# Pre-normalised 16-head graph attention with adjacency bias and residual

A Trainium2 kernel in raw Bass, and a series of changes to it. Each change is traced through the code, then its result is given.

For each of 16 samples the kernel normalises x, forms q, k and v from high and low float32r parts, and runs 64 units, each one head and one tile of 128 rows, through scores, softmax, transpose and the product with v. Each engine has its own instruction stream, and TensorE, VectorE and ScalarE walk the same 64 slots per sample: TensorE makes scores and transposes, VectorE adds adj and finds the row maximum, ScalarE takes exponentials, GpSimd makes the low parts of h and of the attention output and spreads the reciprocals, and the sync engine issues the DMAs. The transpose of unit u runs in slot u + LAG, with LAG = 3, and the output projection and residual of one sample run inside the next (the last sample's at its own end and in a drain). Counting semaphores order the engines; some hazards carry no wait of their own and rest on a count that a neighbouring instruction already awaited.

## The reference

~~~python
import numpy as np
import jax
import jax.numpy as jnp
def _softmax(x, axis=-1):
    return jax.nn.softmax(x, axis=axis)
def _gelu(x):
    return jax.nn.gelu(x, approximate=True)
def _silu(x):
    return jax.nn.silu(x)
def _sigmoid(x):
    return jax.nn.sigmoid(x)
def _layernorm(x, axis=-1, eps=1e-05):
    m = jnp.mean(x, axis=axis, keepdims=True)
    v = jnp.var(x, axis=axis, keepdims=True)
    return (x - m) / jnp.sqrt(v + eps)
def _scatter_add(tgt, idx, src, axis=0):
    return tgt.at[idx].add(src)
def _segment_sum(src, seg, n):
    return jax.ops.segment_sum(src, seg, n)
kernel_name = 'mk_adj_preln_d1_adj_r2_1c4a02'
def setup_inputs(seed: int=0):
    np.random.seed(seed)
    _w = jnp.asarray
    def _rec_inputs():
        import jax
        import jax.numpy as jnp
        _gk = jax.random.key(seed)
        x = 7.22e-05 + 1 * jax.random.normal(jax.random.fold_in(_gk, 1), (16, 512, 512), jnp.float32)
        _a = jax.random.bernoulli(jax.random.fold_in(_gk, 2), 0.03125, (16, 512, 512))
        _a = jnp.logical_or(_a, jnp.swapaxes(_a, -1, -2))
        _a = jnp.logical_or(_a, jnp.eye(512, dtype=bool))
        _af = _a.astype(jnp.float32)
        _af = _af * jax.random.uniform(jax.random.fold_in(_gk, 3), (16, 512, 512), jnp.float32, 0.05, 4.42607)
        adj = _af
        return (x, adj)
    x, adj = _rec_inputs()
    def _L0_gnn_setup():
        import jax, jax.numpy as jnp
        import numpy as np
        NUM_HEADS = 16
        key = jax.random.key(seed)
        ks = jax.random.split(key, 7)
        B, N, D = (16, 256, 512)
        return {'x': jax.random.normal(ks[0], (B, N, D), dtype=jnp.float32), 'spatial_encoding': jax.random.normal(ks[1], (B, N, N), dtype=jnp.float32), 'edge_encoding': jax.random.normal(ks[2], (B, N, N), dtype=jnp.float32), 'Wq': jax.random.normal(ks[3], (D, D), dtype=jnp.float32) * D ** (-0.5), 'Wk': jax.random.normal(ks[4], (D, D), dtype=jnp.float32) * D ** (-0.5), 'Wv': jax.random.normal(ks[5], (D, D), dtype=jnp.float32) * D ** (-0.5), 'Wo': jax.random.normal(ks[6], (D, D), dtype=jnp.float32) * D ** (-0.5)}
    _L0_gnn_all = _L0_gnn_setup()
    _L0_gnn_in = {k: v for k, v in _L0_gnn_all.items() if k in ('Wq', 'Wk', 'Wv', 'Wo')}
    del _L0_gnn_all
    return {'x': x, 'adj': adj, 'L0_gnn_Wq': _L0_gnn_in['Wq'], 'L0_gnn_Wk': _L0_gnn_in['Wk'], 'L0_gnn_Wv': _L0_gnn_in['Wv'], 'L0_gnn_Wo': _L0_gnn_in['Wo']}
def reference(x, adj, L0_gnn_Wq, L0_gnn_Wk, L0_gnn_Wv, L0_gnn_Wo):
    import jax
    import jax.numpy as jnp
    def _L0_gnn_ref(x, spatial_encoding, edge_encoding, Wq, Wk, Wv, Wo):
        import jax, jax.numpy as jnp
        import numpy as np
        NUM_HEADS = 16
        B, N, D = x.shape
        H = NUM_HEADS
        hd = D // H
        scale = D ** (-0.5)
        def split_heads(t):
            return t.reshape(B, N, H, hd).transpose(0, 2, 1, 3)
        q = split_heads(x @ Wq.T)
        k = split_heads(x @ Wk.T)
        v = split_heads(x @ Wv.T)
        bias = (spatial_encoding + edge_encoding)[:, None]
        a = jnp.einsum('bhnd,bhmd->bhnm', q, k) * scale + bias
        row_nonzero = jnp.any(a != 0, axis=-1, keepdims=True)
        a = jnp.where(row_nonzero, a, -jnp.inf)
        p = jax.nn.softmax(a, axis=-1)
        p = jnp.where(jnp.isnan(p), 0.0, p)
        o = jnp.einsum('bhnm,bhmd->bhnd', p, v)
        o = o.transpose(0, 2, 1, 3).reshape(B, N, D)
        return o @ Wo.T
    h = jnp.maximum(_layernorm(x, axis=-1), 0.0)
    x = x + _L0_gnn_ref(h, adj, adj, L0_gnn_Wq, L0_gnn_Wk, L0_gnn_Wv, L0_gnn_Wo)
    return x
_drawn_inputs = setup_inputs
def setup_inputs(seed=0):
    import zlib
    import numpy as np
    out = dict(_drawn_inputs(seed))
    spreads = {}
    factors = {'L0_gnn_Wq': 3.249, 'L0_gnn_Wk': 3.203}
    for name, (base, spread) in spreads.items():
        noise = np.random.default_rng([zlib.crc32(name.encode()), seed]).standard_normal(out[name].shape)
        drawn = base * np.exp(spread * noise) if base else spread * noise
        out[name] = jnp.asarray(drawn.astype(out[name].dtype))
    for name, factor in factors.items():
        out[name] = (out[name] * factor).astype(out[name].dtype)
    return out
~~~

## The kernel

This version passes the check below.

~~~python
from contextlib import ExitStack
import concourse.bass as bass
from concourse import mybir
ALU = mybir.AluOpType
ACT = mybir.ActivationFunctionType
F32 = mybir.dt.float32
F32R = mybir.dt.float32r
P = 128
HEADS = 16
EPS = 1e-5
LAG = 3
RING = 4
QK_PLAN = {(1, "q"): ((0, 1, 2, 3), 3, 4), (1, "k"): ((4, 5, 6, 7), 7, 8),
           (2, "k"): ((11, 12, 13), 15, 16), (2, "q"): ((14, 15, 16), 16, 18),
           (3, "q"): ((28, 29, 30), 30, 32), (3, "k"): ((31, 32, 33), 33, 34),
           (0, "q"): ((40, 41, 42), 42, 43), (0, "k"): ((43, 44, 45, 46), 46, 47)}
O_PLAN = (((8, 9, 10), 11), ((17, 18, 19), 20), ((20, 21, 22, 23), 24), ((24, 25, 26, 27), 30))
LAST_O_EARLY = ((57, 58, 59), (60, 61, 62), (0, 1, 2), (5, 6, 7))
LAST_O = (8, 9, 10, 11)
STATS_PLAN = (25, 26, 27, 28)
AGGREGATE_SLOT = 29
NORMALISE_PLAN = (31, 32, 33, 34)
HT_SLOT = 35
ROUND_O_PLAN = (28, 40, 56, 8)
V_PLAN = ((47, 4), (51, 4), (55, 4), (59, 4))
V_COPY_PLAN = (53, 55, 59)
MOVE_V_SLOT = 7
def graph_attention(nc, x, adj, wq_t, wk_t, wv_t, wo_t, out):
    B, N, D = x.shape
    HD = D // HEADS
    NT = N // P
    KT = D // P
    PER = P // HD
    CHUNKS = HEADS // PER
    UNITS = HEADS * NT
    CU = UNITS // CHUNKS
    GROUPS = UNITS // PER
    PAIRS = GROUPS // 2
    HALF_SCALE = 0.5 * float(D) ** -0.5
    STACK_DMAS = 3 * PER
    assert (N, D, HD, NT, KT, PER, CHUNKS, CU) == (512, 512, 32, 4, 4, 4, 4, 16)
    with ExitStack() as ctx:
        def sb(name, shape, dt=F32):
            return ctx.enter_context(nc.sbuf_tensor(name, shape, dt))
        def ps(name, shape):
            return ctx.enter_context(nc.psum_tensor(name, shape, F32))
        def sem(name):
            return ctx.enter_context(nc.semaphore(name))
        w_hi = {k: sb(f"w{k}_hi", [P, KT, D], F32R) for k in "qkvo"}
        w_lo = {k: sb(f"w{k}_lo", [P, KT, D], F32R) for k in "qkvo"}
        qk_stack = [sb(f"qk_stack{i}", [3 * HD, 2, PER, N], F32R) for i in range(2)]
        q_stack = [stack[:, 0] for stack in qk_stack]
        k_stack = [stack[:, 1] for stack in qk_stack]
        qk_parts = sb("qk_parts", [P, 4, N], F32R)
        q_lo, q_hi, k_hi, k_lo = (qk_parts[:, i, :] for i in range(4))
        hT_hi = sb("hT_hi", [P, KT, N], F32R)
        hT_lo = sb("hT_lo", [P, KT, N], F32R)
        rows = sb("rows", [P, NT, D])
        adj_sb = sb("adj_sb", [P, NT, N])
        v_sb = sb("v_sb", [P, NT, D])
        v_side = sb("v_side", [P, NT, P])
        ring = sb("ring", [P, RING, N])
        pT = sb("pT", [P, 4, PER, N])
        oT = sb("oT", [P, N])
        oT_hi = sb("oT_hi", [P, CHUNKS, N], F32R)
        oT_lo = sb("oT_lo", [P, CHUNKS, N], F32R)
        ident = sb("ident", [P, P])
        stats = sb("stats", [P, NT, 6])
        mean_var = sb("mean_var", [P, NT, 2])
        var_eps = sb("var_eps", [P, NT])
        rstd = sb("rstd", [P, NT])
        shift = sb("shift", [P, NT])
        consts = sb("consts", [P, 3, NT])
        neg_max = sb("neg_max", [P, UNITS])
        row_sum = sb("row_sum", [P, UNITS])
        r_small = sb("r_small", [P, 4, CU])
        shared = sb("shared", [P, N])
        r_row = shared[:, :].rearrange("p (u d) -> p u d", d=HD)
        hT_full = shared
        stage = pT
        s_ps = ps("s_ps", [P, 2, N])
        t_ps = ps("t_ps", [P, 2, N])
        o_ps = ps("o_ps", [P, N])
        proj_ps = ps("proj_ps", [P, 2, N])
        r_ps = ps("r_ps", [P, N])
        ident_ready = sem("ident_ready")
        consts_ready = sem("consts_ready")
        w_in = [sem(f"w_in{i}") for i in range(4)]
        w_hi_done = {k: sem(f"w{k}_hi_done") for k in "qkvo"}
        w_lo_done = {k: sem(f"w{k}_lo_done") for k in "qkvo"}
        x_in = [sem(f"x_in{nt}") for nt in range(NT)]
        adj_in = [sem(f"adj_in{nt}") for nt in range(NT)]
        stats_done = sem("stats_done")
        aggr_done = sem("aggr_done")
        rstd_done = sem("rstd_done")
        h_done = sem("h_done")
        hT_made = sem("hT_made")
        hT_hi_done = sem("hT_hi_done")
        hT_full_done = sem("hT_full_done")
        hT_lo_done = sem("hT_lo_done")
        q_made = sem("q_made")
        k_made = sem("k_made")
        q_hi_done = sem("q_hi_done")
        k_hi_done = sem("k_hi_done")
        q_lo_done = sem("q_lo_done")
        k_lo_done = sem("k_lo_done")
        stack_in = sem("stack_in")
        v_made = sem("v_made")
        v_copied = sem("v_copied")
        v_moved = sem("v_moved")
        scores = sem("scores")
        neg_a = sem("neg_a")
        probs = sem("probs")
        probs_T = sem("probs_T")
        pT_copied = sem("pT_copied")
        pv = sem("pv")
        r_step = sem("r_step")
        r_done = sem("r_done")
        r_T = sem("r_T")
        r_copied = sem("r_copied")
        oT_done = sem("oT_done")
        oT_hi_done = sem("oT_hi_done")
        oT_lo_done = sem("oT_lo_done")
        o_made = sem("o_made")
        out_done = sem("out_done")
        resid_in = [sem(f"resid_in{nt}") for nt in range(NT)]
        stored = [sem(f"stored{nt}") for nt in range(NT)]
        x_t = x.rearrange("b (t p) d -> b p t d", p=P)
        adj_t = adj.rearrange("b (t p) m -> b p t m", p=P)
        out_t = out.rearrange("b (t p) d -> b p t d", p=P)
        def f(ap):
            return ap.bitcast(F32)
        def last_sample(b):
            return isinstance(b, int) and b == B - 1
        def o_bank(b, nt):
            return (proj_ps, s_ps)[nt // 2][:, nt % 2, :] if last_sample(b) else proj_ps[:, nt % 2, :]
        def o_tile(b, nt):
            if nt < (3 if last_sample(b) else 2):
                return rows[:, nt, :]
            return v_side[:, :, :].rearrange("p t d -> p (t d)")
        def unit(u):
            c, rest = divmod(u % UNITS, CU)
            nt, j = divmod(rest, PER)
            return c, nt, j
        def samples(eng, body):
            body(0, first=True)
            with eng.Fori(1, B - 1) as b:
                body(b)
            body(B - 1, last=True)
            body(B, drain=True)
        block = ctx.enter_context(nc.Block())
        @block.sync
        def _(sp):
            def load_x(b, nt):
                sp.dma_start(rows[:, nt, :], x_t[b][:, nt, :]).then_inc(x_in[nt], 16)
            def load_adj(b, nt):
                if not (isinstance(b, int) and b == 0):
                    sp.wait_ge(neg_a, b * UNITS + ((nt + 1) * PER - CU))
                sp.dma_start(adj_sb[:, nt, :], adj_t[b][:, nt, :]).then_inc(adj_in[nt], 16)
            def fill_stack(b, c):
                n = b * CHUNKS + (c + 1)
                sp.wait_ge(q_lo_done, n)
                sp.wait_ge(k_lo_done, n)
                for row, parts in enumerate((slice(1, 3), slice(0, 3, 2), slice(1, 4, 2))):
                    for j in range(PER):
                        sp.dma_start(f(qk_stack[c % 2][row * HD:(row + 1) * HD, :, j, :]),
                                     f(qk_parts[j * HD:(j + 1) * HD, parts, :])).then_inc(stack_in, 16)
            def load_residual(b, nt):
                sp.dma_start(o_tile(b, nt), x_t[b][:, nt, :]).then_inc(resid_in[nt], 16)
            def store(b, nt):
                sp.wait_ge(out_done, b * NT + (nt + 1))
                sp.dma_start(out_t[b][:, nt, :], o_tile(b, nt)).then_inc(stored[nt], 16)
            def body(b, first=False, last=False, drain=False):
                if drain:
                    for nt in range(NT):
                        sp.wait_ge(stored[nt], (b - 1) * 16)
                        load_residual(b - 1, nt)
                    for nt in range(NT):
                        store(b - 1, nt)
                    return
                sp.wait_ge(hT_made, b * KT + KT)
                if not first:
                    load_residual(b - 1, 0)
                    load_residual(b - 1, 1)
                fill_stack(b, 1)
                if not first:
                    store(b - 1, 0)
                    load_residual(b - 1, 2)
                fill_stack(b, 2)
                if not first:
                    store(b - 1, 1)
                for nt in range(NT):
                    if nt < 2 and not first:
                        sp.wait_ge(stored[nt], b * 16)
                    if not last:
                        load_x(b + 1, nt)
                if not first:
                    store(b - 1, 2)
                    sp.wait_ge(stored[2], b * 16)
                    load_residual(b - 1, 3)
                    store(b - 1, 3)
                fill_stack(b, 3)
                if not last:
                    fill_stack(b + 1, 0)
                    for nt in range(NT):
                        load_adj(b + 1, nt)
            for nt in range(NT):
                load_x(0, nt)
            for n, w in enumerate((wq_t, wk_t, wv_t, wo_t)):
                sp.dma_start(stage[:, n], w.rearrange("(t p) n -> p t n", p=P)).then_inc(w_in[n], 16)
            for nt in range(NT):
                load_adj(0, nt)
            fill_stack(0, 0)
            samples(sp, body)
            for nt in range(NT):
                sp.wait_ge(stored[nt], B * 16)
        @block.tensor
        def _(pe):
            def split_product(out_ps, pairs, part, parts, wait=None):
                steps = [(l, r) for lhs, rhs in pairs for l, r in ((lhs[0], rhs[0]), (lhs[1], rhs[0]), (lhs[0], rhs[1]))]
                assert len(steps) % parts == 0
                share = len(steps) // parts
                if wait:
                    done, base = wait
                    pe.wait_ge(done, base + (((part + 1) * share - 1) // 3 + 1))
                for i in range(part * share, (part + 1) * share):
                    mm = nc.tensor.matmul(out_ps, steps[i][0], steps[i][1], start=(i == 0), stop=(i == len(steps) - 1))
                return mm if part == parts - 1 else None
            def qk(b, c, which, part, parts):
                bank = "qk".index(which)
                if part == 0:
                    if isinstance(b, int) and b == 0 and c == 0:
                        pe.wait_ge(hT_lo_done, KT - 1 + bank)
                        pe.wait_ge(w_lo_done[which], 1)
                    elif c == 0:
                        pe.wait_ge(hT_full_done, b * KT + (bank - 1))
                    elif c == 1:
                        pe.wait_ge(v_copied, b * (2 * NT) + 2 * (NT - 1 + bank))
                    elif (c, which) == (2, "k") or isinstance(b, int) and b == 0:
                        pe.wait_ge((q_lo_done, k_lo_done)[bank], b * CHUNKS + c)
                    else:
                        tile = {(2, "q"): 0, (3, "q"): 2, (3, "k"): 3}[c, which]
                        pe.wait_ge(out_done, b * NT + (tile + 1 - NT))
                cols = slice(c * P, (c + 1) * P)
                mm = split_product(proj_ps[:, bank, :],
                                   [((w_hi[which][:, k, cols], w_lo[which][:, k, cols]), (hT_hi[:, k, :], hT_lo[:, k, :]))
                                    for k in range(KT)], part, parts, (hT_lo_done, b * KT) if c == 0 else None)
                if mm:
                    mm.then_inc((q_made, k_made)[bank], 1)
            def v_rows(b, nt, part, parts):
                if part == 0:
                    if nt < 2:
                        pe.wait_ge((q_lo_done, k_lo_done)[nt], b * CHUNKS + 1)
                    else:
                        pe.wait_ge(v_copied, b * (2 * NT) + 2 * (nt - 1))
                rows = slice(nt * P, (nt + 1) * P)
                mm = split_product(proj_ps[:, nt % 2, :],
                                   [((hT_hi[:, k, rows], hT_lo[:, k, rows]), (w_hi["v"][:, k, :], w_lo["v"][:, k, :]))
                                    for k in range(KT)], part, parts)
                if mm:
                    mm.then_inc(v_made, 1)
            def o_rows(b, nt, part, parts):
                if part == 0:
                    if last_sample(b):
                        if nt < 2:
                            pe.wait_ge((q_lo_done, k_lo_done)[nt], B * CHUNKS)
                        else:
                            pe.wait_ge(neg_a, B * UNITS + (nt - NT + 1))
                    elif nt == 3:
                        pe.wait_ge(out_done, b * NT + 2)
                    else:
                        pe.wait_ge((q_lo_done, k_lo_done)[nt % 2], b * CHUNKS + (CHUNKS + (2, 3, 3)[nt]))
                rows = slice(nt * P, (nt + 1) * P)
                mm = split_product(o_bank(b, nt),
                                   [((oT_hi[:, k, rows], oT_lo[:, k, rows]), (w_hi["o"][:, k, :], w_lo["o"][:, k, :]))
                                    for k in range(KT)], part, parts, (oT_lo_done, b * CHUNKS) if nt == 0 else None)
                if mm:
                    mm.then_inc(o_made, 1)
            def transpose_h(b, k):
                if k == 0:
                    pe.wait_ge(h_done, b * NT + NT)
                if isinstance(b, int) and b == 0:
                    if k > 1:
                        pe.wait_ge(hT_lo_done, k - 1)
                elif k < 2:
                    pe.wait_ge((q_lo_done, k_lo_done)[k], b * CHUNKS)
                else:
                    pe.wait_ge(hT_full_done, b * KT + (k - 1 - KT))
                for nt in range(NT):
                    mm = nc.tensor.transpose(proj_ps[:, k % 2, nt * P:(nt + 1) * P], rows[:, nt, k * P:(k + 1) * P],
                                             ident[:, :])
                mm.then_inc(hT_made, 1)
            def make_scores(b, u):
                c, nt, j = unit(u)
                if u % CU == 0:
                    pe.wait_ge(stack_in, b * (CHUNKS * STACK_DMAS * 16) + (u // CU + 1) * STACK_DMAS * 16)
                if not (isinstance(b, int) and b * UNITS + u < 2):
                    pe.wait_ge(neg_a, b * UNITS + (u - 1))
                nc.tensor.matmul(s_ps[:, u % 2, :], q_stack[c % 2][:, j, nt * P:(nt + 1) * P], k_stack[c % 2][:, j, :],
                                 start=True, stop=True).then_inc(scores, 1)
            def transpose_probs(b, u):
                pe.wait_ge(probs, b * UNITS + (u + 1))
                if not (isinstance(b, int) and b * UNITS + u < 2):
                    pe.wait_ge(pT_copied, b * UNITS + (u - 1))
                for m in range(NT):
                    mm = nc.tensor.transpose(t_ps[:, u % 2, m * P:(m + 1) * P], ring[:, u % RING, m * P:(m + 1) * P],
                                             ident[:, :])
                mm.then_inc(probs_T, 1)
            def spread_r(b, c):
                pe.wait_ge(r_done, b * CHUNKS + (c + 1))
                if not (isinstance(b, int) and b == 0 and c == 0):
                    pe.wait_ge(r_copied, b * CHUNKS + c)
                for nt in range(NT):
                    mm = nc.tensor.transpose(r_ps[:, nt * P:(nt + 1) * P],
                                             r_row[:, nt * PER:(nt + 1) * PER, :].rearrange("p j d -> p (j d)"),
                                             ident[:, :])
                mm.then_inc(r_T, 1)
            def weigh_v(b, p, part):
                c, half = divmod(p % PAIRS, 2)
                if part == 0:
                    pe.wait_ge(pT_copied, b * UNITS + (p + 1) * 2 * PER)
                    if half == 0 and not (isinstance(b, int) and b == 0 and p == 0):
                        pe.wait_ge(oT_done, b * CHUNKS + c)
                    if c == CHUNKS - 1 and half == 0:
                        pe.wait_ge(v_moved, b + 1)
                g = 2 * p % 4
                for m in (2 * part, 2 * part + 1):
                    for j in range(PER):
                        h = c * PER + j
                        mm = nc.tensor.matmul(o_ps[j * HD:(j + 1) * HD, half * 2 * P:(half + 1) * 2 * P],
                                              v_sb[:, m, h * HD:(h + 1) * HD], pT[:, g:g + 2, j, m * P:(m + 1) * P],
                                              start=(m == 0), stop=(m == NT - 1), skip_group_check=True)
                if part == 1:
                    mm.then_inc(pv, 1)
            def body(b, first=False, last=False, drain=False):
                for u in range(UNITS if not drain else LAST_O[-1] + 1):
                    t = u % CU
                    if not drain and not (last and u == UNITS - 1):
                        make_scores(b, u + 1)
                    if not (first and u < LAG) and not (drain and u >= LAG):
                        transpose_probs(b, u - LAG)
                    if t == 3 and not (first and u < CU):
                        spread_r(b if u > CU else b - 1, (u // CU - 1) % CHUNKS)
                    if u % 8 in (3, 4) and not (first and u < 11) and not (drain and u > 4):
                        weigh_v(b, (u - 11) // 8, u % 8 - 3)
                    if not drain:
                        for (c, which), (slots, _, _) in QK_PLAN.items():
                            if u in slots and not (last and c == 0):
                                qk(b if c else b + 1, c, which, slots.index(u), len(slots))
                        for nt in range(NT):
                            slots, _ = O_PLAN[nt]
                            if u in slots and not first:
                                o_rows(b - 1, nt, slots.index(u), len(slots))
                            if u in LAST_O_EARLY[nt] and last and nt < 2:
                                o_rows(b, nt, LAST_O_EARLY[nt].index(u), KT)
                    else:
                        for nt in range(NT):
                            if u in LAST_O_EARLY[nt] and nt > 1:
                                o_rows(b - 1, nt, LAST_O_EARLY[nt].index(u), KT)
                            if u == LAST_O[nt]:
                                o_rows(b - 1, nt, KT - 1, KT)
                    if not last and not drain:
                        if HT_SLOT <= u < HT_SLOT + KT:
                            transpose_h(b + 1, u - HT_SLOT)
                        for nt, (start, slots) in enumerate(V_PLAN):
                            if start <= u < start + slots:
                                v_rows(b + 1, nt, u - start, slots)
                    if first and u == UNITS - 1:
                        pe.wait_ge(w_lo_done["o"], 1)
            pe.wait_ge(ident_ready, 2)
            for k in range(KT):
                transpose_h(0, k)
            for which in "qk":
                for part in range(4):
                    qk(0, 0, which, part, 4)
            pe.wait_ge(w_lo_done["v"], 1)
            for nt in range(NT):
                for part in range(2):
                    v_rows(0, nt, part, 2)
            make_scores(0, 0)
            samples(pe, body)
        @block.vector
        def _(dve):
            def split_w(n):
                k = "qkvo"[n]
                dve.wait_ge(w_hi_done[k], 1)
                nc.vector.tensor_tensor(w_lo[k][:, :, :], stage[:, n], f(w_hi[k][:, :, :]),
                                        ALU.subtract).then_inc(w_lo_done[k], 1)
            def split_first_hT(k):
                dve.wait_ge(hT_hi_done, k + 1)
                nc.vector.scalar_tensor_tensor(out=hT_lo[:, k, :], in0=proj_ps[:, k % 2, :], scalar=0.0,
                                               in1=f(hT_hi[:, k, :]), op0=ALU.max,
                                               op1=ALU.subtract).then_inc(hT_lo_done, 1)
            def copy_pT(b, u):
                c, nt, j = unit(u)
                g = u // PER
                dve.wait_ge(probs_T, b * UNITS + (u + 1))
                if j == 0 and isinstance(b, int) and b * GROUPS + g == 3:
                    dve.wait_ge(w_lo_done["o"], 1)
                if j == 0 and not (isinstance(b, int) and b * GROUPS + g < 4):
                    dve.wait_ge(pv, b * PAIRS + (g - 2) // 2)
                nc.vector.tensor_copy(pT[:, g % 4, j, :], t_ps[:, u % 2, :]).then_inc(pT_copied, 1)
            def add_adj_and_max(b, u, wait):
                if wait:
                    dve.wait_ge(scores, b * UNITS + (u + 1))
                nc.vector.tensor_tensor_reduce(ring[:, u % RING, :], s_ps[:, u % 2, :], adj_sb[:, unit(u)[1], :], -2.0, 3e38,
                                               ALU.add, ALU.min, neg_max[:, u:u + 1]).then_inc(neg_a, 1)
            def row_stats(b, nt):
                dve.wait_ge(x_in[nt], b * 16 + 16)
                nc.vector.bn_stats(stats[:, nt, :], rows[:, nt, :]).then_inc(stats_done, 1)
            def aggregate(b):
                if isinstance(b, int):
                    dve.wait_ge(stats_done, b * NT + NT)
                for nt in range(NT):
                    nc.vector.bn_aggr(mean_var[:, nt, :], stats[:, nt, :]).then_inc(aggr_done, 1)
            def split_q(b, c):
                dve.wait_ge(q_hi_done, b * CHUNKS + (c + 1))
                nc.vector.scalar_tensor_tensor(out=q_lo, in0=proj_ps[:, 0, :], scalar=HALF_SCALE, in1=f(q_hi),
                                               op0=ALU.mult, op1=ALU.subtract).then_inc(q_lo_done, 1)
            def split_k(b, c):
                dve.wait_ge(k_hi_done, b * CHUNKS + (c + 1))
                nc.vector.tensor_tensor(k_lo, proj_ps[:, 1, :], f(k_hi), ALU.subtract).then_inc(k_lo_done, 1)
            def invert_sums(b, c):
                cols = slice(c * CU, (c + 1) * CU)
                n = b * (4 * CHUNKS) + 4 * c
                dve.wait_ge(probs, b * UNITS + (c + 1) * CU)
                if not (isinstance(b, int) and b == 0 and c == 0):
                    dve.wait_ge(r_done, b * CHUNKS + c)
                nc.vector.reciprocal(r_small[:, 0, :], row_sum[:, cols]).then_inc(r_step, 1)
                nc.vector.tensor_scalar(r_small[:, 1, :], neg_max[:, cols], 0.0, None, ALU.is_equal).then_inc(r_step, 1)
                dve.wait_ge(r_step, n + 2)
                nc.vector.scalar_tensor_tensor(out=r_small[:, 2, :], in0=row_sum[:, cols], scalar=float(N),
                                               in1=r_small[:, 1, :], op0=ALU.is_equal, op1=ALU.mult).then_inc(r_step, 1)
                dve.wait_ge(r_step, n + 3)
                nc.vector.tensor_scalar(r_small[:, 3, :], r_small[:, 2, :], 0.0, None, ALU.is_equal).then_inc(r_step, 1)
            def normalise_o(b, c):
                dve.wait_ge(r_copied, b * CHUNKS + (c + 1))
                dve.wait_ge(pv, b * PAIRS + (c + 1) * 2)
                nc.vector.tensor_tensor(oT[:, :], o_ps[:, :], oT[:, :], ALU.mult).then_inc(oT_done, 1)
            def move_v(b):
                dve.wait_ge(v_copied, (b + 1) * (2 * NT))
                if not (isinstance(b, int) and b == 0):
                    dve.wait_ge(pv, b * PAIRS)
                nc.vector.tensor_copy(v_sb[:, :, (CHUNKS - 1) * P:D], v_side[:, :, :]).then_inc(v_moved, 1)
            def add_residual(b, nt):
                dve.wait_ge(resid_in[nt], b * 16 + 16)
                dve.wait_ge(o_made, b * NT + (nt + 1))
                nc.vector.tensor_tensor(o_tile(b, nt), o_bank(b, nt), o_tile(b, nt), ALU.add).then_inc(out_done, 1)
            def body(b, first=False, last=False, drain=False):
                for u in range(UNITS if not drain else LAST_O[-1] + 2):
                    t = u % CU
                    if not drain:
                        add_adj_and_max(b, u, first and u <= LAG)
                    if u == AGGREGATE_SLOT and not last and not drain:
                        dve.wait_ge(stats_done, b * NT + 2 * NT)
                    if not last and u == UNITS - 1:
                        dve.wait_ge(adj_in[0], b * 16 + 32)
                    if not first and not drain and u in (PER - 1, 2 * PER - 1, 3 * PER - 1):
                        dve.wait_ge(adj_in[(u + 1) // PER], b * 16 + 16)
                    if not (first and u < LAG) and not (drain and u >= LAG):
                        copy_pT(b, u - LAG)
                    if t == 1 and not (first and u < CU) and not (drain and u > CU):
                        invert_sums(b if u > CU else b - 1, (u // CU - 1) % CHUNKS)
                    if t == 6 and not (first and u < CU) and not (drain and u > CU):
                        normalise_o(b if u > CU else b - 1, (u // CU - 1) % CHUNKS)
                    for (c, which), (_, _, split) in QK_PLAN.items():
                        if u == split and not drain and not (last and c == 0):
                            (split_q if which == "q" else split_k)(b if c else b + 1, c)
                    if u == MOVE_V_SLOT and not drain:
                        move_v(b)
                    for nt in range(NT):
                        if u == (LAST_O[nt] + 1 if drain else O_PLAN[nt][1]) and not first:
                            add_residual(b - 1, nt)
                    if not last and not drain:
                        if u in STATS_PLAN:
                            row_stats(b + 1, STATS_PLAN.index(u))
                        if u == AGGREGATE_SLOT:
                            aggregate(b + 1)
            for nt in range(NT):
                row_stats(0, nt)
            aggregate(0)
            dve.wait_ge(w_in[0], 16)
            nc.vector.tensor_copy(w_hi["q"][:, :, :], stage[:, 0]).then_inc(w_hi_done["q"], 1)
            split_w(0)
            for k in range(KT):
                split_first_hT(k)
            split_w(1)
            split_w(2)
            split_q(0, 0)
            split_k(0, 0)
            for nt in range(NT):
                dve.wait_ge(adj_in[nt], 16)
            samples(dve, body)
        @block.scalar
        def _(act):
            def round_w(n):
                act.wait_ge(w_in[n], 16)
                k = "qkvo"[n]
                nc.scalar.activation(w_hi[k][:, :, :], stage[:, n], ACT.Copy).then_inc(w_hi_done[k], 1)
            def exponentials(b, u):
                act.wait_ge(neg_a, b * UNITS + (u + 1))
                nc.scalar.activation(ring[:, u % RING, :], ring[:, u % RING, :], ACT.Exp, bias=neg_max[:, u:u + 1],
                                     scale=-1.0, accum_out=row_sum[:, u:u + 1]).then_inc(probs, 1)
            def normalise(b, nt):
                act.wait_ge(rstd_done, b * 4 + 4)
                nc.scalar.activation(rows[:, nt, :], rows[:, nt, :], ACT.Identity, bias=shift[:, nt:nt + 1],
                                     scale=rstd[:, nt:nt + 1]).then_inc(h_done, 1)
            def round_hT(b, k):
                act.wait_ge(hT_made, b * KT + (k + 1))
                if k == 0 and not (isinstance(b, int) and b == 0):
                    act.wait_ge(k_made, b * CHUNKS)
                nc.scalar.activation(hT_hi[:, k, :], proj_ps[:, k % 2, :], ACT.Relu).then_inc(hT_hi_done, 1)
                if isinstance(b, int) and b == 0:
                    return
                if k:
                    act.wait_ge(hT_lo_done, b * KT + k)
                else:
                    act.wait_ge(r_T, b * CHUNKS - 2)
                nc.scalar.activation(hT_full[:, :], proj_ps[:, k % 2, :], ACT.Relu).then_inc(hT_full_done, 1)
            def parts_free(b, c):
                if not (isinstance(b, int) and b == 0 and c == 0):
                    act.wait_ge(stack_in, b * (CHUNKS * STACK_DMAS * 16) + c * STACK_DMAS * 16)
            def round_q(b, c):
                act.wait_ge(q_made, b * CHUNKS + (c + 1))
                parts_free(b, c)
                nc.scalar.activation(q_hi, proj_ps[:, 0, :], ACT.Copy, scale=HALF_SCALE).then_inc(q_hi_done, 1)
            def round_k(b, c):
                act.wait_ge(k_made, b * CHUNKS + (c + 1))
                parts_free(b, c)
                nc.scalar.activation(k_hi, proj_ps[:, 1, :], ACT.Copy).then_inc(k_hi_done, 1)
            def copy_v(b, nt):
                act.wait_ge(v_made, b * NT + (nt + 1))
                if nt == 0 and not (isinstance(b, int) and b == 0):
                    act.wait_ge(pv, b * PAIRS - 2)
                    act.wait_ge(v_moved, b)
                    if not (isinstance(b, int) and b == 1):
                        act.wait_ge(stored[NT - 1], b * 16 - 16)
                cut = (CHUNKS - 1) * P
                nc.scalar.activation(v_sb[:, nt, 0:cut], proj_ps[:, nt % 2, 0:cut], ACT.Copy).then_inc(v_copied, 1)
                nc.scalar.activation(v_side[:, nt, :], proj_ps[:, nt % 2, cut:D], ACT.Copy).then_inc(v_copied, 1)
            def copy_r(b, c):
                act.wait_ge(r_T, b * CHUNKS + (c + 1))
                if not (isinstance(b, int) and b == 0 and c == 0):
                    act.wait_ge(oT_lo_done, b * CHUNKS + c)
                nc.scalar.activation(oT[:, :], r_ps[:, :], ACT.Copy).then_inc(r_copied, 1)
            def round_o(b, c):
                act.wait_ge(oT_done, b * CHUNKS + (c + 1))
                if c == 0 and not (isinstance(b, int) and b == 0):
                    act.wait_ge(o_made, b * NT)
                nc.scalar.activation(oT_hi[:, c, :], oT[:, :], ACT.Copy).then_inc(oT_hi_done, 1)
            def body(b, first=False, last=False, drain=False):
                for u in range(UNITS if not drain else CU):
                    t = u % CU
                    if not drain:
                        exponentials(b, u)
                    if t == 4 and not (first and u < CU):
                        copy_r(b if u > CU else b - 1, (u // CU - 1) % CHUNKS)
                    if u in ROUND_O_PLAN and not (first and u < CU):
                        round_o(b if u > CU else b - 1, (u // CU - 1) % CHUNKS)
                    for (c, which), (_, rounded, _) in QK_PLAN.items():
                        if u == rounded and not drain and not (last and c == 0):
                            (round_q if which == "q" else round_k)(b if c else b + 1, c)
                    if u == 0 and not first and not drain:
                        copy_v(b, NT - 1)
                    if not last and not drain:
                        for nt in range(NT):
                            if u == NORMALISE_PLAN[nt]:
                                normalise(b + 1, nt)
                        if HT_SLOT <= u < HT_SLOT + KT:
                            round_hT(b + 1, u - HT_SLOT)
                        for nt in range(NT - 1):
                            if u == sum(V_PLAN[nt]):
                                copy_v(b + 1, nt)
            for nt in range(NT):
                normalise(0, nt)
            round_w(1)
            for k in range(KT):
                round_hT(0, k)
            round_w(2)
            round_q(0, 0)
            round_k(0, 0)
            round_w(3)
            for nt in range(NT):
                copy_v(0, nt)
            samples(act, body)
        @block.gpsimd
        def _(pool):
            nc.gpsimd.memset(ident[:, :], 0.0).then_inc(ident_ready, 1)
            nc.gpsimd.memset(consts[:, 0, :], EPS).then_inc(consts_ready, 1)
            nc.gpsimd.memset(consts[:, 1, :], -0.5).then_inc(consts_ready, 1)
            nc.gpsimd.memset(consts[:, 2, :], -1.0).then_inc(consts_ready, 1)
            pool.wait_ge(ident_ready, 1)
            nc.gpsimd.affine_select(out=ident[:, :], in_=ident[:, :], compare_op=ALU.not_equal, fill=1.0, base=0,
                                    pattern=[[-1, P]], channel_multiplier=1).then_inc(ident_ready, 1)
            def inverse_deviation(b):
                pool.wait_ge(aggr_done, b * NT + NT)
                nc.gpsimd.tensor_tensor(var_eps[:, :], mean_var[:, :, 1], consts[:, 0, :], ALU.add).then_inc(rstd_done, 1)
                pool.wait_ge(rstd_done, b * 4 + 1)
                nc.gpsimd.tensor_tensor(rstd[:, :], var_eps[:, :], consts[:, 1, :], ALU.pow).then_inc(rstd_done, 1)
                pool.wait_ge(rstd_done, b * 4 + 2)
                nc.gpsimd.tensor_tensor(var_eps[:, :], rstd[:, :], consts[:, 2, :], ALU.mult).then_inc(rstd_done, 1)
                pool.wait_ge(rstd_done, b * 4 + 3)
                nc.gpsimd.tensor_tensor(shift[:, :], mean_var[:, :, 0], var_eps[:, :], ALU.mult).then_inc(rstd_done, 1)
            def split_hT(b, k):
                pool.wait_ge(hT_full_done, b * KT + (k + 1 - KT))
                nc.gpsimd.tensor_tensor(hT_lo[:, k, :], hT_full[:, :], f(hT_hi[:, k, :]), ALU.subtract).then_inc(hT_lo_done, 1)
            def repeat_r(b, c):
                pool.wait_ge(r_step, b * (4 * CHUNKS) + 4 * (c + 1))
                if not (isinstance(b, int) and b == 0 and c == 0):
                    pool.wait_ge(r_T, b * CHUNKS + c)
                nc.gpsimd.tensor_tensor(r_row[:, :, :], r_small[:, 0, :].unsqueeze(2).to_broadcast([P, CU, HD]),
                                        r_small[:, 3, :].unsqueeze(2).to_broadcast([P, CU, HD]),
                                        ALU.mult).then_inc(r_done, 1)
            def split_o(b, c):
                pool.wait_ge(oT_hi_done, b * CHUNKS + (c + 1))
                nc.gpsimd.tensor_tensor(oT_lo[:, c, :], oT[:, :], f(oT_hi[:, c, :]), ALU.subtract).then_inc(oT_lo_done, 1)
            def body(b, first=False, last=False, drain=False):
                for c in range(CHUNKS if not drain else 1):
                    if c == 2 and not last and not drain:
                        inverse_deviation(b + 1)
                    if not (first and c == 0):
                        repeat_r(b if c else b - 1, (c - 1) % CHUNKS)
                    if c == 2 and not last and not drain:
                        for k in range(KT):
                            split_hT(b + 1, k)
                    if not (first and c == 0):
                        split_o(b if c else b - 1, (c - 1) % CHUNKS)
            pool.wait_ge(consts_ready, 3)
            inverse_deviation(0)
            pool.wait_ge(w_hi_done["o"], 1)
            nc.gpsimd.tensor_tensor(w_lo["o"][:, :, :], stage[:, 3], f(w_hi["o"][:, :, :]),
                                    ALU.subtract).then_inc(w_lo_done["o"], 1)
            samples(pool, body)
_INS = ["x", "adj", "wq_t", "wk_t", "wv_t", "wo_t"]
def kernel(x, adj, L0_gnn_Wq, L0_gnn_Wk, L0_gnn_Wv, L0_gnn_Wo):
    import numpy as np
    import concourse.bacc as bacc
    from concourse import mybir as mb
    from concourse.bass_utils import run_bass_kernel_spmd
    given = dict(zip(_INS, (x, adj, *(np.asarray(w).T for w in (L0_gnn_Wq, L0_gnn_Wk, L0_gnn_Wv, L0_gnn_Wo)))))
    nc = bacc.Bacc("TRN2", target_bir_lowering=False, num_devices=1)
    arrays, args = {}, []
    for name in _INS:
        a = np.ascontiguousarray(given[name])
        arrays[f"in_{name}"] = a
        args.append(nc.dram_tensor(f"in_{name}", a.shape, mb.dt.from_np(a.dtype), kind="ExternalInput").ap())
    shape = tuple(np.asarray(x).shape)
    args.append(nc.dram_tensor("out_0", shape, mb.dt.from_np(np.dtype("float32")), kind="ExternalOutput").ap())
    graph_attention(nc, *args)
    r = run_bass_kernel_spmd(nc, [arrays], core_ids=[0])
    return r.results[0]["out_0"]
~~~

## The check

Each version is built for the chip and then run in the instruction-level simulator with its race detector on. The run must end, and the outputs must be finite and agree with the reference within bounds. A version can fail by a data race (a PSUM bank conflict among them), a semaphore race, a deadlock, NaN or inf, wrong values, a read of memory that it has not written, or a refusal by the build. The simulator fills memory that was never written with NaN and refuses most reads of bytes that still belong to an earlier tile.

## Change 1, to the kernel above

~~~diff
--- before.py
+++ after.py
@@ -12,8 +12,8 @@
 RING = 4
 QK_PLAN = {(1, "q"): ((0, 1, 2, 3), 3, 4), (1, "k"): ((4, 5, 6, 7), 7, 8),
            (2, "k"): ((11, 12, 13), 15, 16), (2, "q"): ((14, 15, 16), 16, 18),
-           (3, "q"): ((28, 29, 30), 30, 32), (3, "k"): ((31, 32, 33), 33, 34),
-           (0, "q"): ((40, 41, 42), 42, 43), (0, "k"): ((43, 44, 45, 46), 46, 47)}
+           (3, "q"): ((28, 29, 30), 30, 31), (3, "k"): ((31, 32, 33), 33, 34),
+           (0, "q"): ((39, 40, 41, 42), 42, 43), (0, "k"): ((43, 44, 45, 46), 46, 47)}
 O_PLAN = (((8, 9, 10), 11), ((17, 18, 19), 20), ((20, 21, 22, 23), 24), ((24, 25, 26, 27), 30))
 LAST_O_EARLY = ((57, 58, 59), (60, 61, 62), (0, 1, 2), (5, 6, 7))
 LAST_O = (8, 9, 10, 11)
@@ -21,9 +21,10 @@
 AGGREGATE_SLOT = 29
 NORMALISE_PLAN = (31, 32, 33, 34)
 HT_SLOT = 35
-ROUND_O_PLAN = (28, 40, 56, 8)
+ROUND_O_PLAN = (28, 39, 55, 7)
+ACT_COPY_SLOTS = (5, 8, 11, 17, 18, 20, 21, 24, 25, 26, 27, 28, 30, 31, 33, 34, 37, 43, 47, 49, 53)
 V_PLAN = ((47, 4), (51, 4), (55, 4), (59, 4))
-V_COPY_PLAN = (53, 55, 59)
+V_COPY_PLAN = (54, 55, 59)
 MOVE_V_SLOT = 7
 def graph_attention(nc, x, adj, wq_t, wk_t, wv_t, wo_t, out):
     B, N, D = x.shape
@@ -113,6 +114,7 @@
         probs = sem("probs")
         probs_T = sem("probs_T")
         pT_copied = sem("pT_copied")
+        pT_copied_act = sem("pT_copied_act")
         pv = sem("pv")
         r_step = sem("r_step")
         r_done = sem("r_done")
@@ -130,6 +132,12 @@
         out_t = out.rearrange("b (t p) d -> b p t d", p=P)
         def f(ap):
             return ap.bitcast(F32)
+        def copies(b, u):
+            turns, slot = divmod(u + LAG, UNITS)
+            act = turns * len(ACT_COPY_SLOTS) + sum(s <= slot for s in ACT_COPY_SLOTS)
+            return b * (UNITS - len(ACT_COPY_SLOTS)) + (u + 1 - act), b * len(ACT_COPY_SLOTS) + act
+        def copied_by_act(u):
+            return (u + LAG) % UNITS in ACT_COPY_SLOTS
         def last_sample(b):
             return isinstance(b, int) and b == B - 1
         def o_bank(b, nt):
@@ -301,7 +309,8 @@
             def transpose_probs(b, u):
                 pe.wait_ge(probs, b * UNITS + (u + 1))
                 if not (isinstance(b, int) and b * UNITS + u < 2):
-                    pe.wait_ge(pT_copied, b * UNITS + (u - 1))
+                    by_act = copied_by_act(u - 2)
+                    pe.wait_ge(pT_copied_act if by_act else pT_copied, copies(b, u - 2)[by_act])
                 for m in range(NT):
                     mm = nc.tensor.transpose(t_ps[:, u % 2, m * P:(m + 1) * P], ring[:, u % RING, m * P:(m + 1) * P],
                                              ident[:, :])
@@ -318,7 +327,8 @@
             def weigh_v(b, p, part):
                 c, half = divmod(p % PAIRS, 2)
                 if part == 0:
-                    pe.wait_ge(pT_copied, b * UNITS + (p + 1) * 2 * PER)
+                    for copied, n in zip((pT_copied, pT_copied_act), copies(b, (p + 1) * 2 * PER - 1)):
+                        pe.wait_ge(copied, n)
                     if half == 0 and not (isinstance(b, int) and b == 0 and p == 0):
                         pe.wait_ge(oT_done, b * CHUNKS + c)
                     if c == CHUNKS - 1 and half == 0:
@@ -449,6 +459,8 @@
             def body(b, first=False, last=False, drain=False):
                 for u in range(UNITS if not drain else LAST_O[-1] + 2):
                     t = u % CU
+                    if isinstance(b, int) and (u - 1) in ACT_COPY_SLOTS and not drain:
+                        dve.wait_ge(probs_T, b * UNITS + (u - LAG))
                     if not drain:
                         add_adj_and_max(b, u, first and u <= LAG)
                     if u == AGGREGATE_SLOT and not last and not drain:
@@ -457,11 +469,14 @@
                         dve.wait_ge(adj_in[0], b * 16 + 32)
                     if not first and not drain and u in (PER - 1, 2 * PER - 1, 3 * PER - 1):
                         dve.wait_ge(adj_in[(u + 1) // PER], b * 16 + 16)
-                    if not (first and u < LAG) and not (drain and u >= LAG):
+                    if u in ACT_COPY_SLOTS:
+                        if not isinstance(b, int):
+                            dve.wait_ge(probs_T, b * UNITS + (u - LAG + 1))
+                    elif not (first and u < LAG) and not (drain and u >= LAG):
                         copy_pT(b, u - LAG)
                     if t == 1 and not (first and u < CU) and not (drain and u > CU):
                         invert_sums(b if u > CU else b - 1, (u // CU - 1) % CHUNKS)
-                    if t == 6 and not (first and u < CU) and not (drain and u > CU):
+                    if t == 5 and not (first and u < CU) and not (drain and u > CU):
                         normalise_o(b if u > CU else b - 1, (u // CU - 1) % CHUNKS)
                     for (c, which), (_, _, split) in QK_PLAN.items():
                         if u == split and not drain and not (last and c == 0):
@@ -501,6 +516,14 @@
                 act.wait_ge(neg_a, b * UNITS + (u + 1))
                 nc.scalar.activation(ring[:, u % RING, :], ring[:, u % RING, :], ACT.Exp, bias=neg_max[:, u:u + 1],
                                      scale=-1.0, accum_out=row_sum[:, u:u + 1]).then_inc(probs, 1)
+            def copy_pT(b, u):
+                g = u // PER
+                act.wait_ge(probs_T, b * UNITS + (u + 1))
+                if isinstance(b, int) and b == 0 and g < 4:
+                    act.wait_ge(w_lo_done["qkvo"[g]], 1)
+                else:
+                    act.wait_ge(pv, b * PAIRS + (g - 2) // 2)
+                nc.scalar.activation(pT[:, g % 4, u % PER, :], t_ps[:, u % 2, :], ACT.Copy).then_inc(pT_copied_act, 1)
             def normalise(b, nt):
                 act.wait_ge(rstd_done, b * 4 + 4)
                 nc.scalar.activation(rows[:, nt, :], rows[:, nt, :], ACT.Identity, bias=shift[:, nt:nt + 1],
@@ -553,6 +576,8 @@
                     t = u % CU
                     if not drain:
                         exponentials(b, u)
+                        if u in ACT_COPY_SLOTS:
+                            copy_pT(b, u - LAG)
                     if t == 4 and not (first and u < CU):
                         copy_r(b if u > CU else b - 1, (u // CU - 1) % CHUNKS)
                     if u in ROUND_O_PLAN and not (first and u < CU):
~~~

The change moves the pT copies of 21 slots per sample from VectorE to ScalarE, counts them on pT_copied_act, and shifts several plan slots. Two things are to be checked: whether the VectorE waits on probs_T still order each unguarded add_adj_and_max after its scores and after the last read of its ring slot, and whether the counts from copies cover every t_ps and pT copy awaited.

PE slot u issues `make_scores(b, u + 1)`, then `transpose_probs(b, u - LAG)`, which raises probs_T to b*64 + u - 2. The Trainium skill's TensorE page has matmuls complete in program order, so that count covers the scores of unit u + 1 and the read of ring slot (u - 3) % 4, which unit u + 1 overwrites. In the 21 moved slots the loop awaits this count in the slot itself; integer bodies await it one slot later, before `add_adj_and_max`. Slots 3 and 63 stay on VectorE, so slot 4 of the first body and every slot 0 are covered too.

`copies` maps unit u to slot u + 3. Unit 63 gives 43 and 21, together 64; unit -5 gives -4 and 0, and slots 63, 0, 1, 2 are indeed VectorE's. `transpose_probs` awaits the counter of whichever engine copied u - 2; `weigh_v` awaits both.

ScalarE guards every pT write by pv or w_lo_done. VectorE guards only j == 0, and units 8, 24, 28, 40 and 44 left it; yet PE runs the `weigh_v` of group g - 4 at least seven slots before transposing group g, so probs_T covers those writes.

Verdict: it passes the check.

Result: the version passed the check.

## Change 2, to the kernel above

~~~diff
--- before.py
+++ after.py
@@ -526,15 +526,12 @@
                 nc.scalar.activation(q_hi, proj_ps[:, 0, :], ACT.Copy, scale=HALF_SCALE).then_inc(q_hi_done, 1)
             def round_k(b, c):
                 act.wait_ge(k_made, b * CHUNKS + (c + 1))
-                parts_free(b, c)
                 nc.scalar.activation(k_hi, proj_ps[:, 1, :], ACT.Copy).then_inc(k_hi_done, 1)
             def copy_v(b, nt):
                 act.wait_ge(v_made, b * NT + (nt + 1))
                 if nt == 0 and not (isinstance(b, int) and b == 0):
                     act.wait_ge(pv, b * PAIRS - 2)
                     act.wait_ge(v_moved, b)
-                    if not (isinstance(b, int) and b == 1):
-                        act.wait_ge(stored[NT - 1], b * 16 - 16)
                 cut = (CHUNKS - 1) * P
                 nc.scalar.activation(v_sb[:, nt, 0:cut], proj_ps[:, nt % 2, 0:cut], ACT.Copy).then_inc(v_copied, 1)
                 nc.scalar.activation(v_side[:, nt, :], proj_ps[:, nt % 2, cut:D], ACT.Copy).then_inc(v_copied, 1)
~~~

The change removes the parts_free call from round_k and the wait on stored[NT - 1] from copy_v. Two things are to be checked: whether each write of k_hi still follows the fill_stack DMAs that read the previous chunk from qk_parts, and whether the first write of v_side in copy_v still follows the store of the output tile held there.

`round_k` writes k_hi, index 2 of qk_parts. Each `fill_stack` issues 12 DMAs that read qk_parts, 192 counts per chunk; the first of `fill_stack(0, 1)` reads `slice(1, 3)`, q_hi and k_hi, and takes stack_in from 192 to 208. `round_q` keeps its `parts_free`, which covers k wherever q is rounded first: slots 3 and 7, 30 and 33, 42 and 46. Chunk 2 rounds k in slot 15 and q in slot 16.

So `round_k(0, 2)` waits for k_made 3, from PE slots 11 to 13, and follows an exponential that needs the scores of unit 15, from PE slot 14. Both chains, and `round_q(0, 1)`, know only stack_in 192. Count 384 is first awaited by PE slot 15 and by `round_q(0, 2)`. Nothing places this write after the chunk 1 reads.

For v_side, `copy_v` in slot 51 follows `round_q` in slot 42, whose count includes `fill_stack(b, 3)`, issued after `store(b - 1, 3)`. Both spread over 16 engines, and the Trainium skill's DMA page lets an increment land only after that engine's earlier writes, so that place is ordered. The k_hi write races.

Verdict: it fails with a data race.

Result: the version failed with a data race.

~~~text
RaceCondition: Single-core race (core 0)
WRITE(qk_parts) without proper synchronization with prior op READ(qk_parts) that updates stack_in to 208, but this WRITE only waited on stack_in >= 192. The prior op is SDMA packets on HWDGE queue of SP (qSPDynamicHW) engines 0,1,2,3,4,5,6,7,8,9,10,11,12,13,14,15 (#24 on engine 0).
Prior Instruction I-81 :  SP DMACopy wait:S[k_lo_done]>=2 out=[dt.float32@qk_stack1_set:[[4096, 32], [2048, 2], [1, 512]]] in=[dt.float32@qk_parts_set+512:[[2048, 32], [512, 2], [1, 512]]] queue=qSPDynamicHW mode=Copy oob_is_err=True cce_op=AluOpType.bypass single_packet=False ant_dge_precooked=False  update:S[stack_in]+=16
[cut]
~~~

## Change 3, on top of change 1

~~~diff
--- before.py
+++ after.py
@@ -22,7 +22,7 @@
 NORMALISE_PLAN = (31, 32, 33, 34)
 HT_SLOT = 35
 ROUND_O_PLAN = (28, 39, 55, 7)
-ACT_COPY_SLOTS = (5, 8, 11, 17, 18, 20, 21, 24, 25, 26, 27, 28, 30, 31, 33, 34, 37, 43, 47, 49, 53)
+ACT_COPY_SLOTS = (1, 4, 5, 8, 11, 17, 20, 21, 24, 25, 27, 28, 30, 31, 33, 43, 47, 49, 53)
 V_PLAN = ((47, 4), (51, 4), (55, 4), (59, 4))
 V_COPY_PLAN = (54, 55, 59)
 MOVE_V_SLOT = 7
@@ -135,6 +135,7 @@
         def copies(b, u):
             turns, slot = divmod(u + LAG, UNITS)
             act = turns * len(ACT_COPY_SLOTS) + sum(s <= slot for s in ACT_COPY_SLOTS)
+            act -= sum(s < LAG for s in ACT_COPY_SLOTS)
             return b * (UNITS - len(ACT_COPY_SLOTS)) + (u + 1 - act), b * len(ACT_COPY_SLOTS) + act
         def copied_by_act(u):
             return (u + LAG) % UNITS in ACT_COPY_SLOTS
@@ -459,7 +460,7 @@
             def body(b, first=False, last=False, drain=False):
                 for u in range(UNITS if not drain else LAST_O[-1] + 2):
                     t = u % CU
-                    if isinstance(b, int) and (u - 1) in ACT_COPY_SLOTS and not drain:
+                    if isinstance(b, int) and (u - 1) in ACT_COPY_SLOTS and not drain and not (first and u <= LAG):
                         dve.wait_ge(probs_T, b * UNITS + (u - LAG))
                     if not drain:
                         add_adj_and_max(b, u, first and u <= LAG)
@@ -576,8 +577,8 @@
                     t = u % CU
                     if not drain:
                         exponentials(b, u)
-                        if u in ACT_COPY_SLOTS:
-                            copy_pT(b, u - LAG)
+                    if u in ACT_COPY_SLOTS and not (first and u < LAG) and not (drain and u >= LAG):
+                        copy_pT(b, u - LAG)
                     if t == 4 and not (first and u < CU):
                         copy_r(b if u > CU else b - 1, (u // CU - 1) % CHUNKS)
                     if u in ROUND_O_PLAN and not (first and u < CU):
@@ -594,7 +595,7 @@
                         if HT_SLOT <= u < HT_SLOT + KT:
                             round_hT(b + 1, u - HT_SLOT)
                         for nt in range(NT - 1):
-                            if u == sum(V_PLAN[nt]):
+                            if u == V_COPY_PLAN[nt]:
                                 copy_v(b + 1, nt)
             for nt in range(NT):
                 normalise(0, nt)
~~~

The change picks a new set of 19 ACT_COPY_SLOTS including slot 1, lets ScalarE copy in the drain, and times copy_v by V_COPY_PLAN. Two things are to be checked: whether copies gives the right pT_copied and pT_copied_act counts across the sample boundary, and whether add_adj_and_max stays ordered after scores and ring reads around slots 1 and 4 in every body.

Slot 1 now belongs to ScalarE, but the first body copies nothing below slot 3. `act -= sum(s < LAG for s in ACT_COPY_SLOTS)` subtracts that one. Unit 62 (turn 1, slot 1) gives ScalarE 19 and unit 61 gives 18; unit 63 gives 45 and 19, together 64. Unit -3 gives -1 and -1, matching units 62 and 63 still uncopied. ScalarE's calls total 18 + 14*19 + 19 + 1 = 304 = 16*19, the last from drain slot 1, now outside `if not drain`. VectorE's total 43 + 14*45 + 45 + 2 = 720 = 16*45. Every awaited count is reached.

In the first body `add_adj_and_max` awaits scores itself through slot 3, and the ring is fresh, so the wait dropped by `not (first and u <= LAG)` guards nothing. Slot 4 follows VectorE's copy in slot 3; slots 5 and 6 await probs_T 2 and 3. The last body's slot 2 awaits 15*64 - 1, and loop slot 1 awaits b*64 - 1, both the transpose of unit -2. The drain adds no scores.

`copy_v` in slots 54, 55 and 59 follows v_rows ending at PE slots 50, 54 and 58, and the first two free their banks for PE slots 55 and 59.

Verdict: it passes the check.

Result: the version passed the check.

## Change 4, on top of change 1

~~~diff
--- before.py
+++ after.py
@@ -576,13 +576,11 @@
                     t = u % CU
                     if not drain:
                         exponentials(b, u)
-                        if u in ACT_COPY_SLOTS:
-                            copy_pT(b, u - LAG)
                     if t == 4 and not (first and u < CU):
                         copy_r(b if u > CU else b - 1, (u // CU - 1) % CHUNKS)
-                    if u in ROUND_O_PLAN and not (first and u < CU):
+                    if t == 8 and not (first and u < CU):
                         round_o(b if u > CU else b - 1, (u // CU - 1) % CHUNKS)
-                    for (c, which), (_, rounded, _) in QK_PLAN.items():
+                    for (c, which), (_, _, rounded) in QK_PLAN.items():
                         if u == rounded and not drain and not (last and c == 0):
                             (round_q if which == "q" else round_k)(b if c else b + 1, c)
                     if u == 0 and not first and not drain:
@@ -646,10 +644,13 @@
                     if not (first and c == 0):
                         repeat_r(b if c else b - 1, (c - 1) % CHUNKS)
                     if c == 2 and not last and not drain:
-                        for k in range(KT):
+                        for k in range(2):
                             split_hT(b + 1, k)
                     if not (first and c == 0):
                         split_o(b if c else b - 1, (c - 1) % CHUNKS)
+                    if c == 2 and not last and not drain:
+                        for k in range(2, KT):
+                            split_hT(b + 1, k)
             pool.wait_ge(consts_ready, 3)
             inverse_deviation(0)
             pool.wait_ge(w_hi_done["o"], 1)
~~~

The change drops the copy_pT call from the ScalarE body, moves round_o and the q and k rounding to other slots, and places split_o between two halves of split_hT. Two things are to be checked: whether pT_copied_act reaches every count that transpose_probs and weigh_v await, and whether round_hT, split_hT, round_o and split_o wait on one another without a cycle.

`transpose_probs(b, u)` frees its t_ps bank by awaiting the copy of unit u - 2, and `copied_by_act` sends that wait to pT_copied_act when slot u + 1 is in ACT_COPY_SLOTS. VectorE still leaves those slots out. The only increment of pT_copied_act stands in ScalarE's `copy_pT`, which no line calls now, so it stays 0.

Slot 5, unit 2, is the first such slot. In slot 7 of sample 0, PE reaches `transpose_probs(0, 4)`, awaits `copies(0, 2)[1]`, which is 1, and stands with probs_T at 4. VectorE in slot 7 raises neg_a to 8, then `copy_pT(0, 4)` awaits probs_T 5. ScalarE in slot 8 awaits neg_a 9. GpSimd's `repeat_r` awaits r_step 4, which VectorE produces in slot 17. No engine left can raise pT_copied_act.

The second place holds another fault. In slot 38 `round_hT(1, 3)` awaits hT_lo_done 7 from `split_hT(1, 2)`, which stands behind `split_o(0, 1)`; that awaits oT_hi_done 2 from `round_o` in slot 40, behind slot 38 on ScalarE. PE has already stopped in slot 7 of the same sample, so the missing count is met first.

Verdict: it deadlocks.

Result: the version deadlocked.

~~~text
DeadlockException: Deadlock detected!
simulate(): machine quiescent with 41 timeline(s) still parked — deadlock:
  core 0 I-3567: parked on SemWait { wait: SyncWait { sync_type: semaphore, id: 143, ant_name: Some("probs_T"), wait_mode: sem_ge_imm, wait_value: Some(5), wait_reg: None }, receive_overhead_ns: 7 }
  core 0 I-3569: parked on DeviceAcquire { device: Engine { engine: DVE, component: WAIT_STAGE }, role: OTHER, parts: DeviceParts { mask: 65535, mode: 0 } }
  core 0 I-3570: parked on DeviceAcquire { device: Engine { engine: DVE, component: WAIT_STAGE }, role: OTHER, parts: DeviceParts { mask: 65535, mode: 0 } }
  core 0 I-3572: parked on DeviceAcquire { device: Engine { engine: DVE, component: WAIT_STAGE }, role: OTHER, parts: DeviceParts { mask: 65535, mode: 0 } }
[cut]
~~~
